# A change to a kernel

A Trainium2 kernel in raw Bass. Each change is traced through the code before it is run; then its result is given, and at the end why.

## The inputs

From the reference program:

~~~python
kernel_name = 'mk_cond_resid_d1_seqx_r2_14ba42'
~~~

The reference program's inputs, by name, type and shape:

~~~text
x: float32 [16, 512, 512]
cond_64: float32 [16, 64]
mask_BxS_bf1: bool [16, 512]
L0_cond_g_norm: float32 [512]
L0_cond_Wq: float32 [512, 1024]
L0_cond_Wkv: float32 [512, 128]
L0_cond_q_scale: float32 [64]
L0_cond_k_scale: float32 [64]
L0_cond_null_attn_bias: float32 [16]
L0_cond_w0: float32 [1, 512]
L0_cond_b0: float32 [512]
L0_cond_g0: float32 [512]
L0_cond_w1: float32 [512, 512]
L0_cond_b1: float32 [512]
L0_cond_g1: float32 [512]
L0_cond_w2: float32 [512, 16]
L0_cond_b2: float32 [16]
L0_cond_Wout: float32 [1024, 512]
L0_cond_g_out: float32 [512]
~~~

## The kernel

This version passes the check below. Parts that the changes do not touch are left out, as marked.

~~~python
import concourse.bass as bass
from concourse import mybir
# ... lines 3 to 9 stand in the diff
    P = 128
    B, S, D = x.shape
    NT = S // P
    TILES = B * NT
    DC = D // P
    DH = q_scale.shape[0]
    H = null_bias.shape[0]
    INNER = H * DH
    PAIRS = H // 2
    HALF = INNER // 2
    KVN = 2 * DH + H
    QUAD = 4
    TW = S + P
    SCALE, LN_EPS, L2_EPS = 8.0, 1e-5, 1e-12
# ... lines 24 to 30 stand in the diff
    with ctx:
        def sb(name, shape, dt=f32):
            return ctx.enter_context(nc.sbuf_tensor(name, shape, dt))
        def sem(name):
            return ctx.enter_context(nc.semaphore(name))
        wq_h, wq_l = sb("wq_h", [P, DC, INNER], f32r), sb("wq_l", [P, DC, INNER], f32r)
# ... lines 37 to 70 stand in the diff
        o_st, o_mv, o_ve, o_rs = sb("o_st", [P, 6]), sb("o_mv", [P, 2]), sb("o_ve", [P, 1]), sb("o_rs", [P, 1])
        g_norm_c, b2_c, v_null = sb("g_norm_c", [P, DC]), sb("b2_c", [H, 1]), sb("v_null", [P, 1])
        w2_sb, pos = sb("w2_sb", [P, DC, H]), sb("pos", [P, NT])
        s_st, s_mv, s_ve, s_rs = sb("s_st", [P, NT, 6]), sb("s_mv", [P, NT, 2]), sb("s_ve", [P, NT]), sb("s_rs", [P, NT])
        psum = [ctx.enter_context(nc.psum_tensor(f"bank{i}", [P, 512], f32)) for i in range(8)]
        score_bank, pT_bank, o_bank, m0, m1 = psum[0:SR], psum[SR:SR + 2], psum[5], psum[6], psum[7]
        x_loaded = [sem(f"x_loaded{i}") for i in range(4)]
        y_stored = [sem(f"y_stored{i}") for i in range(2)]
        mask_loaded = sem("mask_loaded")
        xT_made, kv_made, q_made, qT_made = sem("xT_made"), sem("kv_made"), sem("q_made"), sem("qT_made")
# ... lines 81 to 86 stand in the diff
        xTl_ready, norm2_done, norm2c_done, q_norm_done = sem("xTl_ready"), sem("norm2_done"), sem("norm2c_done"), sem("q_norm_done")
        k_norm_done, qTl_ready, kTl_ready, mask_ready = sem("k_norm_done"), sem("qTl_ready"), sem("kTl_ready"), sem("mask_ready")
        biased, null_d_done, den_done, rden_done = sem("biased"), sem("null_d_done"), sem("den_done"), sem("rden_done")
        pT_odd, oTl_ready = sem("pT_odd"), sem("oTl_ready")
        o_st_done, o_mv_done, o_ve_done, z_done, y_done = sem("o_st_done"), sem("o_mv_done"), sem("o_ve_done"), sem("z_done"), sem("y_done")
# ... lines 92 to 97 stand in the diff
        k_null_ve, k_null_rs, v_null_placed = sem("k_null_ve"), sem("k_null_rs"), sem("v_null_placed")
        mlp_link, mlp_ve, mlp_rs, mlp_affine = sem("mlp_link"), sem("mlp_ve"), sem("mlp_rs"), sem("mlp_affine")
        mlp_tanh, mlp_silu, hT_made, hT_ready, h2_made = sem("mlp_tanh"), sem("mlp_silu"), sem("hT_made"), sem("hT_ready"), sem("h2_made")
# ... lines 101 to 112 stand in the diff
        hT = probs[:, 16:20, :]
        mlp_h, mlp_w1, mlp_w0 = bias[:, 0:4, :], bias[:, 4:8, :], bias[:, 8, :]
        mlp_b, mlp_g = (bias[:, 9, :], bias[:, 11, :]), (bias[:, 10, :], bias[:, 12, :])
        tanh = [bias[:, 13 + i, :] for i in range(3)]
        block = ctx.enter_context(nc.Block())
        def need(eng, semaphore, value):
            if not isinstance(value, int) or value > 0:
                eng.wait_ge(semaphore, value)
# ... lines 121 to 124 left out
        def tile_of(b, j):
            return b * NT + j
        def real(b, j, offset=0):
            return not isinstance(b, int) or 0 <= b * NT + j + offset < TILES
        def where(b, j, offset):
            return b + (j + offset) // NT, (j + offset) % NT
# ... lines 131 to 143 left out
        def head_at(b, j, h, lag):
            off, hh = (h - lag) // H, (h - lag) % H
            bb, jj = where(b, j, off)
            return bb, jj, hh, real(b, j, off)
        def lo_half(eng, dst, src, hi):
            return eng.tensor_tensor(dst, src, hi.bitcast(f32), ALU.subtract)
        @block.sync
        def _(sp):
# ... lines 152 to 154 left out
            sp.dma_start(k_null, bcast(cond[0, :])).then_inc(dma_small, 16)
            sp.dma_start(qk_tmp[:, 0, :], bcast(q_scale)).then_inc(dma_small, 16)
            sp.dma_start(qk_tmp[:, 1, :], bcast(k_scale)).then_inc(dma_small, 16)
            for i in range(2):
                sp.dma_start(v_null[i * DH:(i + 1) * DH, :], cond[1, :].rearrange("(p a) -> p a", a=1)).then_inc(dma_small, 16)
# ... lines 160 to 167 left out
            sp.dma_start(wkv_f[:, :, 0:2 * DH], wkv.rearrange("(c p) n -> p c n", p=P)).then_inc(dma_wkv, 16)
# ... lines 169 to 172 left out
            sp.dma_start(table_dram, table).then_inc(table_stored, 16)
# ... lines 174 to 178 left out
            for i in range(4):
                hs = H // 4
                src = bass.AP(table_dram.tensor, i * hs * TW, [[1, P], [TW, hs], [1, S]])
                sp.dma_start(probs[:, i * hs:(i + 1) * hs, :], src).then_inc(table_back[i], 16)
            def step(b, j, h):
                if h == 0 and real(b, j, 3):
                    bb, jj = where(b, j, 3)
                    need_apart(sp, y_done, tile_of(bb, jj) - 4 + 1)
                    sp.dma_start(x_in[:, jj, :], x_v[bb, jj]).then_inc(x_loaded[jj], 16)
                if h == 0 and j == 2 and real(b, j, 2):
                    need_apart(sp, mask_ready, b + 1)
                    sp.dma_start(mask_u8[:], bcast(mask[b + 1, :])).then_inc(mask_loaded, 16)
                if h == H - 1 and real(b, j, -1):
                    bb, jj = where(b, j, -1)
                    need_apart(sp, y_done, tile_of(bb, jj) + 1)
# ... lines 194 to 198 left out
        def _(pe):
            pe.wait_ge(v_null_placed, 1)
            pe.wait_ge(dma_wout, 16)
            for p in range(PAIRS):
                last = nc.tensor.matmul(psum[7][0:H, :], v_null_sel[:, p, :], wout_stage[:, p, :], start=(p == 0), stop=(p == PAIRS - 1))
            last.then_inc(null_w_made, 1)
            pe.wait_ge(ident_made, 2)
            pe.wait_ge(dma_mlp, 7 * 16)
            for layer in range(2):
                pe.wait_ge(mlp_silu, NT * (layer + 1))
                if layer == 1:
                    pe.wait_ge(null_w_ready, 1)
                for c in range(DC):
                    for t in range(NT):
                        last = nc.tensor.transpose(psum[4 * layer + c][:, t * P:(t + 1) * P], mlp_h[:, t, c * P:(c + 1) * P], ident[:])
                    last.then_inc(hT_made, 1)
                pe.wait_ge(hT_ready, DC * (layer + 1))
                if layer == 0:
                    for t in range(NT):
                        for c in range(DC):
                            last = nc.tensor.matmul(psum[t][:], hT[:, c, t * P:(t + 1) * P], mlp_w1[:, c, :], start=(c == 0), stop=(c == DC - 1))
                        last.then_inc(h2_made, 1)
            for c in range(DC):
                last = nc.tensor.matmul(psum[0][0:H, :], w2_sb[:, c, :], hT[:, c, :], start=(c == 0), stop=(c == DC - 1))
            last.then_inc(table_made, 1)
            pe.wait_ge(table_ready, 1)
            for h in range(H):
                if h % 4 == 0:
                    pe.wait_ge(table_back[h // 4], 16)
                if h >= 8:
                    pe.wait_ge(bias_odd if h % 2 else bias_even, (h - 8) // 2 + 1)
                nc.tensor.matmul(psum[h % 8][:], flip[:], probs[:, h, :], start=True, stop=True).then_inc(flipped, 1)
# ... lines 231 to 236 stand in the diff
                return nc.tensor.matmul(dst, a_l, b_h, start=False, stop=last)
            def piece(b, j, h):
                up, (ub, uj) = real(b, j, 1), where(b, j, 1)
                U = tile_of(ub, uj)
                down, (ob, oj) = real(b, j, -1), where(b, j, -1)
# ... lines 242 to 283 stand in the diff
                    for p in range(PAIRS):
                        three(m1[:], oT_h[:, p, :], oT_l[:, p, :], wo_h[:, p, :], wo_l[:, p, :], p == 0, False)
                    nc.tensor.matmul(m1[:], null_pT[:], null_w[:], start=False, stop=True).then_inc(out_made, 1)
            def step(b, j, h):
                bb, jj, hh, there = head_at(b, j, h, LAG_T)
                if there:
                    s = tile_of(bb, jj) * H + hh
                    need(pe, scaled, tile_of(bb, jj) * PAIRS + hh // 2 + 1)
                    need(pe, pT_odd if hh % 2 else pT_even, tile_of(bb, jj) * PAIRS + hh // 2)
                    for k in range(jj + 1):
                        last = nc.tensor.transpose(pT_bank[hh % 2][:, k * P:(k + 1) * P], probs[:, hh, k * P:(k + 1) * P], ident[:])
                    last.then_inc(pT_made, 1)
                bb, jj, hh, there = head_at(b, j, h, LAG_V)
                if there and hh % 2:
                    T, m = tile_of(bb, jj), hh // 2
                    need(pe, pT_even, T * PAIRS + m + 1)
                    need(pe, pT_odd, T * PAIRS + m + 1)
                    if m == 0:
                        need(pe, v_copied, T + 1)
                    if m % 4 == 0:
                        need(pe, oTl_ready, 2 * T + m // 4)
                    c = (m % 4) * P
                    for k in range(jj + 1):
                        for i in range(2):
                            last = nc.tensor.matmul(o_bank[i * DH:(i + 1) * DH, c:c + P], v[:, k, :],
                                                    probs[:, TR + (hh - 1 + i) % PR, k * P:(k + 1) * P],
                                                    start=(k == 0), stop=(k == jj))
                    last.then_inc(pv_made, 1)
                piece(b, j, h)
                if real(b, j):
                    T, n = tile_of(b, j), (j + 1) * P
# ... lines 315 to 329 stand in the diff
            for t in range(NT):
                act.wait_ge(mlp_affine, t + 1)
                if t == 3:
                    act.wait_ge(mlp_silu, 1)
                nc.scalar.activation(tanh[t % 3], mlp_h[:, t, :], ACT.Tanh, scale=0.5).then_inc(mlp_tanh, 1)
            act.wait_ge(dma_wq, 16)
            act.wait_ge(dma_small, 9 * 16)
            for c in range(DC):
                nc.scalar.activation(wq_h[:, c, :], wq_stage[:, c, :], ACT.Copy, scale=g_norm_c[:, c:c + 1]).then_inc(wqh_made, 1)
            for layer in range(2):
                for c in range(DC):
                    act.wait_ge(hT_made, DC * layer + c + 1)
                    if layer == 1 and c == 0:
                        act.wait_ge(h2_made, NT)
                    nc.scalar.activation(hT[:, c, :], psum[4 * layer + c][:], ACT.Copy, scale=0.5).then_inc(hT_ready, 1)
                if layer == 0:
# ... lines 346 to 354 stand in the diff
                        act.wait_ge(mlp_affine, NT + t + 1)
                        act.wait_ge(mlp_silu, t + (2 if t < 3 else NT + 1 - 3))
                        nc.scalar.activation(tanh[(t + 1) % 3], mlp_h[:, t, :], ACT.Tanh, scale=0.5).then_inc(mlp_tanh, 1)
            for h in range(0, H, 2):
                act.wait_ge(flipped, h + 1)
                nc.scalar.activation(bias[:, h, :], psum[h % 8][:], ACT.Copy).then_inc(bias_even, 1)
            def step(b, j, h):
                bb, jj, hh, there = head_at(b, j, h, LAG_T)
                if there and hh % 2 == 0:
                    T = tile_of(bb, jj)
                    need(act, pT_made, T * H + hh + 1)
                    need(act, pv_made, T * PAIRS + hh // 2 - PR // 2 + 1)
                    n = (jj + 1) * P
                    nc.scalar.activation(probs[:, TR + hh % PR, 0:n], pT_bank[0][:, 0:n], ACT.Copy).then_inc(pT_even, 1)
                up, (ub, uj) = real(b, j, 1), where(b, j, 1)
# ... lines 370 to 395 stand in the diff
                        O = tile_of(ob, oj)
# ... lines 397 to 412 stand in the diff
                    nc.scalar.activation(probs[:, h, 0:n], probs[:, h, 0:n], ACT.Exp, bias=neg_max[:, j % 2, h:h + 1],
                                         scale=-1.0, accum_out=sums[:, j % 2, h:h + 1]).then_inc(exp_done, 1)
                    if h % QUAD == QUAD - 1:
                        q = slice(h - QUAD + 1, h + 1)
                        need(act, null_d_done, T * QUAD + h // QUAD + 1)
                        nc.scalar.activation(null_e[:, j % 2, q], null_d[:, j % 2, q], ACT.Exp).then_inc(null_e_done, 1)
            run(act, step)
        @block.vector
        def _(dve):
            linked = [0]
            def link(ins):
                linked[0] += 1
                ins.then_inc(mlp_link, 1)
# ... lines 426 to 431 stand in the diff
                link(nc.vector.tensor_copy(flat[rows, i:i + (PAIRS - 1) * (H + 2) + 1:H + 2], v_null[rows, :].to_broadcast([DH, PAIRS])))
            link(nc.vector.tensor_scalar(neg_null_bias[:], neg_null_bias[:], -1.0, None, ALU.mult))
            link(nc.vector.scalar_tensor_tensor(qk_scale[:], qk_tmp[:, 0, :], SCALE, qk_tmp[:, 1, :], ALU.mult, ALU.mult))
            nc.vector.tensor_tensor(k_null_sq, k_null, k_null, ALU.mult).then_inc(v_null_placed, 1)
            dve.wait_ge(v_null_placed, 1)
            link(nc.vector.tensor_reduce(norm2[:, 0, 0:1], k_null_sq, AX.X, ALU.add))
            nc.vector.tensor_scalar(norm2c[:, 0, 0:1], norm2[:, 0, 0:1], L2_EPS ** 2, None, ALU.max).then_inc(k_null_ve, 1)
            def layer_norm(layer):
                for t in range(NT):
                    link(nc.vector.bn_stats(s_st[:, t, :], mlp_h[:, t, :]))
                    link(nc.vector.bn_aggr(s_mv[:, t, :], s_st[:, t, :]))
                nc.vector.tensor_scalar(s_ve[:], s_mv[:, :, 1], LN_EPS, None, ALU.add).then_inc(mlp_ve, 1)
                dve.wait_ge(mlp_rs, layer + 1)
                for t in range(NT):
                    link(nc.vector.tensor_scalar(mlp_h[:, t, :], mlp_h[:, t, :], s_mv[:, t, 0:1], s_rs[:, t:t + 1], ALU.subtract, ALU.mult))
                    nc.vector.tensor_tensor(mlp_h[:, t, :], mlp_h[:, t, :], mlp_g[layer], ALU.mult).then_inc(mlp_affine, 1)
                for t in range(NT):
                    dve.wait_ge(mlp_tanh, NT * layer + t + 1)
                    nc.vector.scalar_tensor_tensor(mlp_h[:, t, :], tanh[(t + layer) % 3], 1.0, mlp_h[:, t, :], ALU.add, ALU.mult).then_inc(mlp_silu, 1)
            dve.wait_ge(dma_mlp, 7 * 16)
            dve.wait_ge(pos_made, 1)
            for t in range(NT):
                link(nc.vector.scalar_tensor_tensor(mlp_h[:, t, :], mlp_w0, pos[:, t:t + 1], mlp_b[0], ALU.mult, ALU.add))
            layer_norm(0)
            dve.wait_ge(k_null_rs, 1)
# ... lines 457 to 463 stand in the diff
                dve.wait_ge(wk_null, c + 1)
# ... lines 465 to 470 stand in the diff
            layer_norm(1)
            dve.wait_ge(woh_made, 1)
            lo_half(nc.vector, wo_l[:].rearrange("p c n -> p (c n)"), wout_stage.rearrange("p c n -> p (c n)"),
                    wo_h[:].rearrange("p c n -> p (c n)")).then_inc(dve_staged, 1)
            dve.wait_ge(table_made, 1)
            nc.vector.memset(table[:, S:TW], MASKED).then_inc(table_tail, 1)
            nc.vector.tensor_scalar(table[:, 0:S], psum[0][0:H, :], b2_c[:], None, ALU.add).then_inc(table_ready, 1)
            dve.wait_ge(wkh_made, DC)
            for c in range(DC):
                last = nc.vector.scalar_tensor_tensor(wk_l[:, c, :], wkv_f[:, c, :], g_norm_c[:, c:c + 1], wk_h[:, c, :], ALU.mult, ALU.subtract)
            last.then_inc(dve_staged, 1)
            for h in range(1, H, 2):
                dve.wait_ge(flipped, h + 1)
                nc.vector.tensor_copy(bias[:, h, :], psum[h % 8][:]).then_inc(bias_odd, 1)
            def step(b, j, h):
                bb, jj, hh, there = head_at(b, j, h, LAG_T)
                if there and hh % 2:
                    T = tile_of(bb, jj)
                    need(dve, pT_made, T * H + hh + 1)
                    need(dve, pv_made, T * PAIRS + hh // 2 - PR // 2 + 1)
                    n = (jj + 1) * P
                    nc.vector.tensor_copy(probs[:, TR + hh % PR, 0:n], pT_bank[1][:, 0:n]).then_inc(pT_odd, 1)
                up, (ub, uj) = real(b, j, 1), where(b, j, 1)
# ... lines 494 to 527 stand in the diff
                        need(dve, oTh_ready, 2 * tile_of(ob, oj) + grp + 1)
                        lo_half(nc.vector, oT_l[:, grp * 4:grp * 4 + 4, :].rearrange("p c n -> p (c n)"), o_bank[:],
                                oT_h[:, grp * 4:grp * 4 + 4, :].rearrange("p c n -> p (c n)")).then_inc(oTl_ready, 1)
                if real(b, j, 2):
                    lb, lj = where(b, j, 2)
                    L = tile_of(lb, lj)
# ... lines 534 to 540 left out
                    if h == 13:
                        need(dve, x_rs_done, L + 1)
                        need(dve, xT_made, L)
                        nc.vector.tensor_scalar(x_norm[:], x_in[:, lj, :], x_mv[:, 0:1], x_rs[:], ALU.subtract, ALU.mult).then_inc(x_norm_done, 1)
                ob, oj = where(b, j, -1)
                O = tile_of(ob, oj)
                if real(b, j, -1) and h == OUT_AT + 1:
                    need(dve, out_made, O + 1)
                    nc.vector.bn_stats(o_st[:], m1[:]).then_inc(o_st_done, 1)
                    need_apart(dve, o_st_done, O + 1)
                    nc.vector.bn_aggr(o_mv[:], o_st[:]).then_inc(o_mv_done, 1)
                    need(dve, o_mv_done, O + 1)
                    nc.vector.tensor_scalar(o_ve[:], o_mv[:, 1:2], LN_EPS, None, ALU.add).then_inc(o_ve_done, 1)
# ... lines 554 to 566 stand in the diff
                        need(dve, neg_null_s_done, T + 1)
                    need(dve, scores_made, T * H + h + 1)
                    need_apart(dve, pT_made, (T - 1) * H + h + 1)
                    nc.vector.tensor_tensor_reduce(out=probs[:, h, 0:n], in0=score_bank[(j * H + h) % SR][:, 0:n],
                                                   in1=bias[:, h, S - n:S], scale=-1.0,
                                                   scalar=neg_null_s[:, j % 2, h:h + 1], op0=ALU.add, op1=ALU.min,
                                                   accum_out=neg_max[:, j % 2, h:h + 1]).then_inc(biased, 1)
                    if h % QUAD == QUAD - 1:
                        q = slice(h - QUAD + 1, h + 1)
                        need(dve, biased, T * H + h + 1)
                        nc.vector.tensor_tensor(null_d[:, j % 2, q], neg_max[:, j % 2, q], neg_null_s[:, j % 2, q], ALU.subtract).then_inc(null_d_done, 1)
                qb, qj, qh, there = head_at(b, j, h, 1)
                if there and h % QUAD == 0:
                    Q = tile_of(qb, qj) * 4 + qh // QUAD
                    q = slice(qh - QUAD + 1, qh + 1)
                    need(dve, null_e_done, Q + 1)
                    nc.vector.tensor_tensor(den[:, qj % 2, q], sums[:, qj % 2, q], null_e[:, qj % 2, q], ALU.add).then_inc(den_done, 1)
                    need(dve, den_done, Q + 1)
                    nc.vector.reciprocal(rden[:, qj % 2, q], den[:, qj % 2, q]).then_inc(rden_done, 1)
                if real(b, j, -1) and h == OUT_AT + 2:
                    need(dve, z_done, O + 1)
                    need(dve, o_rs_done, O + 1)
                    nc.vector.scalar_tensor_tensor(y[:, oj % 2, :], y[:, oj % 2, :], o_rs[:], x_in[:, oj, :], ALU.mult, ALU.add).then_inc(y_done, 1)
            run(dve, step)
        @block.gpsimd
        def _(pool):
            nc.gpsimd.memset(v_null_sel, 0.0).then_inc(zeroed, 1)
# ... lines 594 to 603 stand in the diff
                                    pattern=[[1, P]], channel_multiplier=1).then_inc(ident_made, 1)
            pool.wait_ge(k_null_ve, 1)
            nc.gpsimd.tensor_tensor(rnorm[:, 0, 0:1], norm2c[:, 0, 0:1], neg_half[:, 0:1], ALU.pow).then_inc(k_null_rs, 1)
            for layer in range(2):
                pool.wait_ge(mlp_ve, layer + 1)
                nc.gpsimd.tensor_tensor(s_rs[:], s_ve[:], neg_half[:, 0:NT], ALU.pow).then_inc(mlp_rs, 1)
            def step(b, j, h):
                qb, qj, qh, there = head_at(b, j, h, 1)
                if there and h % QUAD == 0:
                    T, n = tile_of(qb, qj), (qj + 1) * P
                    need(pool, rden_done, T * 4 + qh // QUAD + 1)
                    for i in range(2):
                        lo = qh - 3 + 2 * i
                        nc.gpsimd.tensor_tensor(probs[:, lo:lo + 2, 0:n], probs[:, lo:lo + 2, 0:n],
                                                rden[:, qj % 2, lo:lo + 2].unsqueeze(2).to_broadcast([P, 2, n]), ALU.mult).then_inc(scaled, 1)
# ... lines 619 to 628 stand in the diff
                    need(pool, rnorm_done, U + 1)
                    nc.gpsimd.tensor_tensor(null_s[:], kv[:, uj % 2, 2 * DH:KVN], rnorm[:, uj % 2, 0:H], ALU.mult).then_inc(null_s_done, 1)
                    need(pool, null_s_done, U + 1)
                    nc.gpsimd.tensor_tensor(neg_null_s[:, uj % 2, :], neg_null_bias[:], null_s[:], ALU.subtract).then_inc(neg_null_s_done, 1)
                if real(b, j) and h == 10:
                    T = tile_of(b, j)
                    if j == 0:
                        need(pool, pv_made, T * PAIRS)
                    need_apart(pool, kv_copied, T + 1)
                    nc.gpsimd.tensor_copy(v[:, j, :], kv[:, j % 2, DH:2 * DH]).then_inc(v_copied, 1)
                if real(b, j, 2) and h == 11:
                    lb, lj = where(b, j, 2)
                    need(pool, x_ve_done, tile_of(lb, lj) + 1)
                    nc.gpsimd.tensor_tensor(x_rs[:], x_ve[:], neg_half[:, 0:1], ALU.pow).then_inc(x_rs_done, 1)
                if real(b, j, -1) and h == OUT_AT + 1:
                    ob, oj = where(b, j, -1)
                    need(pool, o_ve_done, tile_of(ob, oj) + 1)
# ... lines 646 to 650 left out
def kernel(**inputs):
# ... lines 652 to 656 left out
    for name in _INS:
        a = np.ascontiguousarray(inputs[name])
        if a.dtype == np.bool_:
            a = a.view(np.uint8)
        arrays[f"in_{name}"] = a
        args.append(nc.dram_tensor(f"in_{name}", a.shape, mybir.dt.from_np(a.dtype), kind="ExternalInput").ap())
    S, H = inputs['x'].shape[1], inputs['L0_cond_null_attn_bias'].shape[0]
    args.append(nc.dram_tensor("bias_table", (H, S + 128), mybir.dt.float32, kind="Internal").ap())
    args.append(nc.dram_tensor("out", inputs['x'].shape, mybir.dt.float32, kind="ExternalOutput").ap())
# ... lines 666 to 668 left out
~~~

## The check

Each version is built for the chip and then run in the instruction-level simulator with its race detector on. The run must end, and the outputs must be finite and agree with the reference within bounds. A version can fail by a data race, a semaphore race, a deadlock, NaN or inf, wrong values, a read of memory that it has not written, or a refusal by the build. The simulator fills memory that was never written with NaN and refuses most reads of bytes that still belong to an earlier tile.

## Change 1, to the kernel above

~~~diff
--- before.py
+++ after.py
@@ -3,7 +3,7 @@
 from contextlib import ExitStack
 def cond_attention_kernel(nc, x, cond, mask, g_norm, wq, wkv, q_scale, k_scale, null_bias,
                           w0, b0, g0, w1, b1, g1, w2, b2, wout, g_out, table_dram, out):
-    f32, f32r, bf16, u8 = mybir.dt.float32, mybir.dt.float32r, mybir.dt.bfloat16, mybir.dt.uint8
+    f32, f32r, u8 = mybir.dt.float32, mybir.dt.float32r, mybir.dt.uint8
     ALU = mybir.AluOpType
     ACT = mybir.ActivationFunctionType
     AX = mybir.AxisListType
@@ -24,7 +24,10 @@
     MASKED = -1.5e38
     LAG_T, LAG_V = 8, 10
     TR, PR, SR = 16, 4, 3
-    X_AT, KV_AT, Q0_AT, Q1_AT, QT0_AT, P0T_AT, QT1_AT, OUT_AT, KT_AT = 0, 2, 4, 5, 10, 11, 12, 13, 14
+    X_AT, KV_AT, Q_AT, NULL_AT, OUT_AT, KT_AT = 1, 3, (6, 7), 9, 11, 14
+    NORM_AT = Q_AT[1] + 3
+    QT_AT = (12, 0, 2, 4)
+    QT_TILE = (1, 0, 0, 0)
     x_v = x.rearrange("b (t p) d -> b t p d", p=P)
     out_v = out.rearrange("b (t p) d -> b t p d", p=P)
     ctx = ExitStack()
@@ -37,34 +40,34 @@
         wk_h, wk_l = sb("wk_h", [P, DC, KVN], f32r), sb("wk_l", [P, DC, KVN], f32r)
         wo_h, wo_l = sb("wo_h", [P, PAIRS, D], f32r), sb("wo_l", [P, PAIRS, D], f32r)
         bias = sb("bias", [P, H, S])
-        null_w = sb("null_w", [H, D])
+        null_w = sb("null_w", [96, D], f32r)
         ident, flip = sb("ident", [P, P]), sb("flip", [P, P])
         g_out_b = sb("g_out_b", [P, D])
         qk_scale = sb("qk_scale", [P, DH])
         neg_null_bias = sb("neg_null_bias", [P, H])
         neg_half = sb("neg_half", [P, H + 1])
-        ones64 = sb("ones64", [P, P], bf16)
         x_in = sb("x_in", [P, 4, D])
         x_norm = sb("x_norm", [P, D])
         xT_h, xT_l = sb("xT_h", [P, DC, P], f32r), sb("xT_l", [P, DC, P], f32r)
         kv = sb("kv", [P, 2, KVN])
-        squares = sb("squares", [P, 2, HALF])
+        q_raw = sb("q_raw", [P, INNER])
+        k_squares = sb("k_squares", [P, DH])
         norm2 = sb("norm2", [P, 2, H + 1])
         norm2c = sb("norm2c", [P, 2, H + 1])
         rnorm = sb("rnorm", [P, 2, H + 1])
-        q_norm = sb("q_norm", [P, INNER])
+        q_norm = sb("q_norm", [P, H // 2, 2, DH])
         k_norm = sb("k_norm", [P, 2, DH])
         null_s = sb("null_s", [P, H])
         neg_null_s = sb("neg_null_s", [P, 2, H])
-        qT_h, qT_l = sb("qT_h", [P, 2, PAIRS, P], f32r), sb("qT_l", [P, 2, PAIRS, P], f32r)
-        kT_h, kT_l = sb("kT_h", [P, S], f32r), sb("kT_l", [P, S], f32r)
+        q_hh, q_l1 = sb("q_hh", [P, H, P], f32r), sb("q_l1", [P, H, P], f32r)
+        k_hl, k_hm, k_h = sb("k_hl", [P, S], f32r), sb("k_hm", [P, S], f32r), sb("k_h", [P, P], f32r)
         v = sb("v", [P, NT, DH])
-        mask_u8, mask_b = sb("mask_u8", [P, S], u8), sb("mask_b", [P, S], bf16)
+        mask_u8 = sb("mask_u8", [P, S], u8)
         probs = sb("probs", [P, TR + PR, S])
         neg_max, sums, null_e = sb("neg_max", [P, 2, H]), sb("sums", [P, 2, H]), sb("null_e", [P, 2, H])
         null_d, den, rden = sb("null_d", [P, 2, H]), sb("den", [P, 2, H]), sb("rden", [P, 2, H])
-        null_p = sb("null_p", [P, 2, H])
-        null_pT = sb("null_pT", [H, P])
+        null_p = sb("null_p", [P, 2, 3, 32])
+        null_pT = sb("null_pT", [96, P], f32r)
         oT_h, oT_l = sb("oT_h", [P, PAIRS, P], f32r), sb("oT_l", [P, PAIRS, P], f32r)
         y = sb("y", [P, 2, D])
         x_st, x_mv, x_ve, x_rs = sb("x_st", [P, 6]), sb("x_mv", [P, 2]), sb("x_ve", [P, 1]), sb("x_rs", [P, 1])
@@ -81,6 +84,7 @@
         kT_made, null_pT_made, out_made = sem("kT_made"), sem("null_pT_made"), sem("out_made")
         scores_made, pT_made, pv_made = sem("scores_made"), sem("pT_made"), sem("pv_made")
         xTh_ready, kv_copied, k_sq, q_sq = sem("xTh_ready"), sem("kv_copied"), sem("k_sq"), sem("q_sq")
+        q_copied = sem("q_copied")
         qTh_ready, kTh_ready, null_pT_ready = sem("qTh_ready"), sem("kTh_ready"), sem("null_pT_ready")
         exp_done, null_e_done, pT_even, oTh_ready = sem("exp_done"), sem("null_e_done"), sem("pT_even"), sem("oTh_ready")
         x_st_done, x_mv_done, x_ve_done, x_norm_done = sem("x_st_done"), sem("x_mv_done"), sem("x_ve_done"), sem("x_norm_done")
@@ -92,6 +96,7 @@
         x_rs_done, rnorm_done, null_s_done, neg_null_s_done = sem("x_rs_done"), sem("rnorm_done"), sem("null_s_done"), sem("neg_null_s_done")
         scaled, null_p_done, v_copied, o_rs_done = sem("scaled"), sem("null_p_done"), sem("v_copied"), sem("o_rs_done")
         passed = sem("passed")
+        null_pT_hi = sem("null_pT_hi")
         dma_wq, dma_wout, dma_wkv, dma_small, dma_mlp = sem("dma_wq"), sem("dma_wout"), sem("dma_wkv"), sem("dma_small"), sem("dma_mlp")
         table_stored, table_back = sem("table_stored"), [sem(f"table_back{i}") for i in range(4)]
         zeroed, table_tail, ident_made, pos_made = sem("zeroed"), sem("table_tail"), sem("ident_made"), sem("pos_made")
@@ -101,12 +106,15 @@
         wqh_made, wkh_made, woh_made, wk_null = sem("wqh_made"), sem("wkh_made"), sem("woh_made"), sem("wk_null")
         dve_staged = sem("dve_staged")
         null_w_made, null_w_ready = sem("null_w_made"), sem("null_w_ready")
+        null_w_hi, null_w_lo = sem("null_w_hi"), sem("null_w_lo")
         table_made, table_ready = sem("table_made"), sem("table_ready")
         flipped, bias_even, bias_odd = sem("flipped"), sem("bias_even"), sem("bias_odd")
-        v_null_sel = q_norm[:, 0:PAIRS * H].rearrange("p (a h) -> p a h", a=PAIRS)
-        k_null, k_null_sq = q_norm[:, 512:512 + DH], q_norm[:, 576:576 + DH]
-        qk_tmp = q_norm[:, 640:640 + 2 * DH].rearrange("p (a d) -> p a d", a=2)
-        table = squares[0:H].rearrange("p a n -> p (a n)")[:, 0:TW]
+        q_norm_flat = q_norm[:].rearrange("p a b d -> p (a b d)")
+        v_null_sel = q_norm_flat[:, 0:PAIRS * H].rearrange("p (a h) -> p a h", a=PAIRS)
+        k_null, k_null_sq = q_norm_flat[:, 512:512 + DH], q_norm_flat[:, 576:576 + DH]
+        qk_tmp = q_norm_flat[:, 640:640 + 2 * DH].rearrange("p (a d) -> p a d", a=2)
+        table = q_raw[0:H, 0:TW]
+        null_w_tmp = x_norm[0:H, :]
         wkv_f = y[:].rearrange("p a n -> p (a n)")[:, 0:DC * KVN].rearrange("p (c n) -> p c n", c=DC)
         wq_stage = probs[:, 0:8, :].rearrange("p (c a) n -> p c (a n)", c=DC)
         wout_stage = probs[:, 8:16, :]
@@ -231,6 +239,8 @@
             pe.wait_ge(bias_even, H // 2)
             pe.wait_ge(bias_odd, H // 2)
             pe.wait_ge(dve_staged, 3)
+            pe.wait_ge(null_w_ready, 1)
+            pe.wait_ge(zeroed, 6)
             def three(dst, a_h, a_l, b_h, b_l, first, last):
                 nc.tensor.matmul(dst, a_h, b_h, start=first, stop=False)
                 nc.tensor.matmul(dst, a_h, b_l, start=False, stop=False)
@@ -242,42 +252,47 @@
                 O = tile_of(ob, oj)
                 if h == X_AT and up:
                     need(pe, x_norm_done, U + 1)
-                    need(pe, kTl_ready, U)
+                    need(pe, z_done, U - 2)
                     for c in range(DC):
-                        last = nc.tensor.transpose(m0[:, c * P:(c + 1) * P], x_norm[:, c * P:(c + 1) * P], ident[:])
+                        last = nc.tensor.transpose(m1[:, c * P:(c + 1) * P], x_norm[:, c * P:(c + 1) * P], ident[:])
                     last.then_inc(xT_made, 1)
                 if h == KV_AT and up:
                     need(pe, xTl_ready, U + 1)
-                    need(pe, z_done, U - 2)
                     for c in range(DC):
                         last = three(m1[:, 0:KVN], xT_h[:, c, :], xT_l[:, c, :], wk_h[:, c, :], wk_l[:, c, :], c == 0, c == DC - 1)
                     last.then_inc(kv_made, 1)
-                for half, at, bank in ((0, Q0_AT, m0), (1, Q1_AT, m1)):
-                    if h == at and up:
+                for half, bank in ((0, m0), (1, m1)):
+                    if h == Q_AT[half] and up:
                         if half:
                             need(pe, kv_copied, U + 1)
+                        else:
+                            need(pe, qTl_ready, 4 * U)
                         cols = slice(half * HALF, (half + 1) * HALF)
                         for c in range(DC):
                             last = three(bank[:], xT_h[:, c, :], xT_l[:, c, :], wq_h[:, c, cols], wq_l[:, c, cols], c == 0, c == DC - 1)
                         last.then_inc(q_made, 1)
-                for half, at in ((0, QT0_AT), (1, QT1_AT)):
-                    if h == at and up:
-                        need(pe, q_norm_done, 2 * U + 2)
-                        if half:
-                            need(pe, qTl_ready, 2 * U + 1)
-                        for i in range(PAIRS // 2):
-                            c = half * HALF + i * P
-                            last = nc.tensor.transpose(m0[:, i * P:(i + 1) * P], q_norm[:, c:c + P], ident[:])
+                for i in range(4):
+                    if h == QT_AT[i] and real(b, j, QT_TILE[i]):
+                        V = tile_of(*where(b, j, QT_TILE[i]))
+                        need(pe, q_norm_done, 2 * V + i // 2 + 1)
+                        if i == 0:
+                            need(pe, norm2_done, 2 * V + 1)
+                        elif i == 1:
+                            need(pe, kTl_ready, V + 1)
+                        else:
+                            need(pe, qTl_ready, 4 * V + i)
+                        for k in range(4):
+                            last = nc.tensor.transpose(m0[:, k * P:(k + 1) * P], q_norm[:, (i % 2) * 4 + k].rearrange("p a d -> p (a d)"), ident[:])
                         last.then_inc(qT_made, 1)
                 if h == KT_AT and up:
                     need(pe, k_norm_done, U + 1)
-                    need(pe, qTl_ready, 2 * U + 2)
+                    need(pe, qTl_ready, 4 * U + 1)
                     nc.tensor.transpose(m0[:, 0:P], k_norm[:].rearrange("p a d -> p (a d)"), ident[:]).then_inc(kT_made, 1)
-                if h == P0T_AT and down:
+                if h == NULL_AT and down:
                     need(pe, null_p_done, 4 * O + 4)
                     if up:
-                        need(pe, q_norm_done, 2 * U + 2)
-                    nc.tensor.transpose(m1[0:H, 0:P], null_p[:, oj % 2, :], ident[:]).then_inc(null_pT_made, 1)
+                        need(pe, norm2_done, 2 * U + 2)
+                    nc.tensor.transpose(m1[0:96, 0:P], null_p[:, oj % 2].rearrange("p a h -> p (a h)"), ident[:]).then_inc(null_pT_made, 1)
                 if h == OUT_AT and down:
                     need(pe, null_pT_ready, O + 1)
                     need(pe, oTl_ready, 2 * O + 2)
@@ -315,15 +330,13 @@
                     if h == 0:
                         need(pe, kTl_ready, T + 1)
                         need(pe, mask_ready, b + 1)
-                    if h % 8 == 0:
-                        need(pe, qTl_ready, 2 * T + h // 8 + 1)
+                    if h % QUAD == 0:
+                        need(pe, qTl_ready, 4 * T + h // QUAD + 1)
                     before = ring_before(j * H + h, SR)
                     need(pe, biased, b * NT * H + before + 1)
                     bank = score_bank[(j * H + h) % SR]
-                    rows = slice((h % 2) * DH, (h % 2 + 1) * DH)
-                    nc.tensor.matmul(bank[:, 0:n], ones64[rows, :], mask_b[rows, 0:n], start=True, stop=False)
-                    three(bank[:, 0:n], qT_h[rows, j % 2, h // 2, :], qT_l[rows, j % 2, h // 2, :],
-                          kT_h[rows, 0:n], kT_l[rows, 0:n], False, True).then_inc(scores_made, 1)
+                    nc.tensor.matmul(bank[:, 0:n], q_hh[:, h, :], k_hl[:, 0:n], start=True, stop=False)
+                    nc.tensor.matmul(bank[:, 0:n], q_l1[:, h, :], k_hm[:, 0:n], start=False, stop=True).then_inc(scores_made, 1)
             run(pe, step)
         @block.scalar
         def _(act):
@@ -346,9 +359,13 @@
                     act.wait_ge(dma_wout, 16)
                     nc.scalar.activation(wo_h[:].rearrange("p c n -> p (c n)"), wout_stage.rearrange("p c n -> p (c n)"), ACT.Copy).then_inc(woh_made, 1)
                     act.wait_ge(null_w_made, 1)
-                    nc.scalar.activation(null_w[:], psum[7][0:H, :], ACT.Copy).then_inc(null_w_ready, 1)
+                    act.wait_ge(zeroed, 6)
+                    for i in range(2):
+                        nc.scalar.activation(null_w[32 * i:32 * i + H, :], psum[7][0:H, :], ACT.Copy).then_inc(null_w_hi, 1)
                     act.wait_ge(wk_null, DC)
                     act.wait_ge(dma_wkv, 16)
+                    act.wait_ge(null_w_lo, 1)
+                    nc.scalar.activation(null_w[64:64 + H, :], null_w_tmp, ACT.Copy).then_inc(null_w_ready, 1)
                     for c in range(DC):
                         nc.scalar.activation(wk_h[:, c, :], wkv_f[:, c, :], ACT.Copy, scale=g_norm_c[:, c:c + 1]).then_inc(wkh_made, 1)
                     for t in range(NT):
@@ -370,26 +387,27 @@
                 U = tile_of(ub, uj)
                 if up and h == X_AT + 1:
                     need(act, xT_made, U + 1)
-                    nc.scalar.activation(xT_h[:].rearrange("p c n -> p (c n)"), m0[:], ACT.Copy).then_inc(xTh_ready, 1)
+                    nc.scalar.activation(xT_h[:].rearrange("p c n -> p (c n)"), m1[:], ACT.Copy).then_inc(xTh_ready, 1)
                 if up and h == KV_AT + 1:
                     need(act, kv_made, U + 1)
                     need(act, v_copied, U - 1)
                     nc.scalar.activation(kv[:, uj % 2, :], m1[:, 0:KVN], ACT.Copy).then_inc(kv_copied, 1)
                     need(act, kv_copied, U + 1)
-                    nc.scalar.activation(squares[:, 0, 0:DH], kv[:, uj % 2, 0:DH], ACT.Square,
+                    nc.scalar.activation(k_squares[:], kv[:, uj % 2, 0:DH], ACT.Square,
                                          accum_out=norm2[:, uj % 2, H:H + 1]).then_inc(k_sq, 1)
-                for half, at, bank in ((0, Q0_AT, m0), (1, Q1_AT, m1)):
-                    if up and h == at + 1:
+                for half, bank in ((0, m0), (1, m1)):
+                    if up and h == Q_AT[half] + 1:
                         need(act, q_made, 2 * U + half + 1)
-                        need(act, norm2_done, 2 * U + half - 1)
-                        if half == 0:
-                            need(act, k_sq, U + 1)
-                        nc.scalar.activation(squares[:, half, :], bank[:], ACT.Square).then_inc(q_sq, 1)
-                for half, at in ((0, QT0_AT), (1, QT1_AT)):
-                    if up and h == at + 1:
-                        need(act, qT_made, 2 * U + half + 1)
-                        need(act, scores_made, (U - 1) * H)
-                        nc.scalar.activation(qT_h[:, uj % 2, half * 4:half * 4 + 4, :].rearrange("p c n -> p (c n)"), m0[:], ACT.Copy).then_inc(qTh_ready, 1)
+                        need(act, q_norm_done, 2 * U)
+                        nc.scalar.activation(q_raw[:, half * HALF:(half + 1) * HALF], bank[:], ACT.Copy).then_inc(q_copied, 1)
+                        need(act, q_copied, 2 * U + half + 1)
+                        nc.scalar.activation(bank[:], bank[:], ACT.Square).then_inc(q_sq, 1)
+                for i in range(4):
+                    if h == QT_AT[i] + 1 and real(b, j, QT_TILE[i]):
+                        V = tile_of(*where(b, j, QT_TILE[i]))
+                        need(act, qT_made, 4 * V + i + 1)
+                        need(act, scores_made, (V - 1) * H + 4 * i + 4)
+                        nc.scalar.activation(q_hh[:, 4 * i:4 * i + 4, :].rearrange("p c n -> p (c n)"), m0[:], ACT.Copy).then_inc(qTh_ready, 1)
                 for grp, at in ((0, 2), (1, 10)):
                     if real(b, j, -1) and h == at:
                         ob, oj = where(b, j, -1)
@@ -397,16 +415,18 @@
                         need(act, pv_made, O * PAIRS + 4 * grp + 4)
                         need(act, out_made, O)
                         nc.scalar.activation(oT_h[:, grp * 4:grp * 4 + 4, :].rearrange("p c n -> p (c n)"), o_bank[:], ACT.Copy).then_inc(oTh_ready, 1)
-                if real(b, j, -1) and h == P0T_AT + 1:
+                if real(b, j, -1) and h == NULL_AT + 1:
                     ob, oj = where(b, j, -1)
                     need(act, null_pT_made, tile_of(ob, oj) + 1)
                     need(act, out_made, tile_of(ob, oj))
-                    nc.scalar.activation(null_pT[:], m1[0:H, 0:P], ACT.Copy).then_inc(null_pT_ready, 1)
+                    nc.scalar.activation(null_pT[:], m1[0:96, 0:P], ACT.Copy).then_inc(null_pT_hi, 1)
                 if up and h == KT_AT + 1:
                     need(act, kT_made, U + 1)
                     if uj == 0:
                         need(act, scores_made, U * H)
-                    nc.scalar.activation(kT_h[:, uj * P:(uj + 1) * P], m0[:, 0:P], ACT.Copy).then_inc(kTh_ready, 1)
+                    nc.scalar.activation(k_h[:], m0[:, 0:P], ACT.Copy)
+                    nc.scalar.activation(k_hm[0:DH, uj * P:(uj + 1) * P], m0[0:DH, 0:P], ACT.Copy)
+                    nc.scalar.activation(k_hl[0:DH, uj * P:(uj + 1) * P], m0[0:DH, 0:P], ACT.Copy).then_inc(kTh_ready, 1)
                 if real(b, j):
                     T, n = tile_of(b, j), (j + 1) * P
                     need(act, biased, T * H + h + 1)
@@ -426,6 +446,7 @@
                 dve.wait_ge(mlp_link, linked[0])
             dve.wait_ge(dma_small, 9 * 16)
             dve.wait_ge(zeroed, 1)
+            link(nc.vector.memset(q_l1[DH:P].bitcast(f32), 1.0 / DH))
             for i in range(2):
                 rows = slice(i * DH, (i + 1) * DH)
                 flat = v_null_sel.rearrange("p a h -> p (a h)")
@@ -457,7 +478,7 @@
             link(nc.vector.scalar_tensor_tensor(k_null, k_null, rnorm[:, 0, 0:1], qk_scale[:], ALU.mult, ALU.mult))
             dve.wait_ge(dma_wq, 16)
             for c in range(DC):
-                both = squares[:].rearrange("p a n -> p (a n)").rearrange("p (h d) -> p h d", d=DH)
+                both = q_raw[:].rearrange("p (h d) -> p h d", d=DH)
                 link(nc.vector.tensor_tensor(both, wq_stage[:, c, :].rearrange("p (h d) -> p h d", d=DH),
                                              k_null.unsqueeze(1).to_broadcast([P, H, DH]), ALU.mult))
                 nc.vector.tensor_reduce(wkv_f[:, c, 2 * DH:KVN], both, AX.X, ALU.add).then_inc(wk_null, 1)
@@ -465,6 +486,8 @@
                 dve.wait_ge(wqh_made, c + 1)
                 last = nc.vector.scalar_tensor_tensor(wq_l[:, c, :], wq_stage[:, c, :], g_norm_c[:, c:c + 1], wq_h[:, c, :], ALU.mult, ALU.subtract)
             last.then_inc(dve_staged, 1)
+            dve.wait_ge(null_w_hi, 2)
+            lo_half(nc.vector, null_w_tmp, psum[7][0:H, :], null_w[0:H, :]).then_inc(null_w_lo, 1)
             for t in range(NT):
                 dve.wait_ge(h2_made, t + 1)
                 link(nc.vector.tensor_tensor(mlp_h[:, t, :], psum[t][:], mlp_b[1], ALU.add))
@@ -494,34 +517,42 @@
                 U = tile_of(ub, uj)
                 if up and h == X_AT + 1:
                     need(dve, xTh_ready, U + 1)
-                    lo_half(nc.vector, xT_l[:].rearrange("p c n -> p (c n)"), m0[:], xT_h[:].rearrange("p c n -> p (c n)")).then_inc(xTl_ready, 1)
-                for half, at in ((0, Q0_AT), (1, Q1_AT)):
-                    if up and h == at + 2:
+                    lo_half(nc.vector, xT_l[:].rearrange("p c n -> p (c n)"), m1[:], xT_h[:].rearrange("p c n -> p (c n)")).then_inc(xTl_ready, 1)
+                for half, bank in ((0, m0), (1, m1)):
+                    if up and h == Q_AT[half] + 2:
                         need(dve, q_sq, 2 * U + half + 1)
                         nc.vector.tensor_reduce(norm2[:, uj % 2, half * 8:half * 8 + 8],
-                                                squares[:, half, :].rearrange("p (a d) -> p a d", d=DH),
+                                                bank[:].rearrange("p (a d) -> p a d", d=DH),
                                                 AX.X, ALU.add).then_inc(norm2_done, 1)
-                if up and h == Q1_AT + 2:
+                if up and h == Q_AT[1] + 2:
                     need(dve, norm2_done, 2 * U + 2)
                     need(dve, k_sq, U + 1)
                     nc.vector.tensor_scalar(norm2c[:, uj % 2, :], norm2[:, uj % 2, :], L2_EPS ** 2, None, ALU.max).then_inc(norm2c_done, 1)
-                if up and h == QT0_AT - 1:
+                def norm_queries(V, vj, half):
+                    r = rnorm[:, vj % 2, half * 8:half * 8 + 8]
+                    for i in range(2):
+                        last = nc.vector.tensor_tensor(q_norm[:, :, i, :],
+                                                       q_raw[:, half * HALF:(half + 1) * HALF].rearrange("p (a d) -> p a d", d=DH),
+                                                       r.unsqueeze(2).to_broadcast([P, 8, DH]), ALU.mult)
+                    last.then_inc(q_norm_done, 1)
+                if up and h == NORM_AT:
                     need(dve, rnorm_done, U + 1)
-                    need(dve, qT_made, 2 * U)
-                    for half, bank in ((0, m0), (1, m1)):
-                        r = rnorm[:, uj % 2, half * 8:half * 8 + 8].unsqueeze(2).to_broadcast([P, 8, DH])
-                        nc.vector.tensor_tensor(q_norm[:, half * HALF:(half + 1) * HALF].rearrange("p (a d) -> p a d", d=DH),
-                                                bank[:].rearrange("p (a d) -> p a d", d=DH), r, ALU.mult).then_inc(q_norm_done, 1)
+                    need(dve, qT_made, 4 * U)
+                    norm_queries(U, uj, 0)
                     need(dve, kT_made, U)
                     need(dve, kv_copied, U + 1)
                     nc.vector.scalar_tensor_tensor(k_norm[:], kv[:, uj % 2, 0:DH].unsqueeze(1).to_broadcast([P, 2, DH]),
                                                    rnorm[:, uj % 2, H:H + 1], qk_scale[:].unsqueeze(1).to_broadcast([P, 2, DH]),
                                                    ALU.mult, ALU.mult).then_inc(k_norm_done, 1)
-                for half, at in ((0, QT0_AT), (1, QT1_AT)):
-                    if up and h == at + 1:
-                        need(dve, qTh_ready, 2 * U + half + 1)
-                        lo_half(nc.vector, qT_l[:, uj % 2, half * 4:half * 4 + 4, :].rearrange("p c n -> p (c n)"), m0[:],
-                                qT_h[:, uj % 2, half * 4:half * 4 + 4, :].rearrange("p c n -> p (c n)")).then_inc(qTl_ready, 1)
+                for i in range(4):
+                    if h == QT_AT[i] + 1 and real(b, j, QT_TILE[i]):
+                        vb, vj = where(b, j, QT_TILE[i])
+                        V = tile_of(vb, vj)
+                        need(dve, qTh_ready, 4 * V + i + 1)
+                        lo_half(nc.vector, q_l1[0:DH, 4 * i:4 * i + 4, :].rearrange("p c n -> p (c n)"), m0[0:DH, :],
+                                q_hh[0:DH, 4 * i:4 * i + 4, :].rearrange("p c n -> p (c n)")).then_inc(qTl_ready, 1)
+                        if i == 1:
+                            norm_queries(V, vj, 1)
                 for grp, at in ((0, 2), (1, 10)):
                     if real(b, j, -1) and h == at:
                         ob, oj = where(b, j, -1)
@@ -554,13 +585,17 @@
                 if real(b, j, -1) and h == OUT_AT + 2:
                     need(dve, y_stored[oj % 2], 16 * (ob * (NT // 2) + oj // 2))
                     nc.vector.scalar_tensor_tensor(y[:, oj % 2, :], m1[:], o_mv[:, 0:1], g_out_b[:], ALU.subtract, ALU.mult).then_inc(z_done, 1)
+                if real(b, j, -1) and h == NULL_AT + 1:
+                    ob, oj = where(b, j, -1)
+                    need(dve, null_pT_hi, tile_of(ob, oj) + 1)
+                    lo_half(nc.vector, null_pT[32:64, :], m1[32:64, 0:P], null_pT[32:64, :]).then_inc(null_pT_ready, 1)
                 if up and h == KT_AT + 1:
                     if uj == 0:
                         need(dve, mask_loaded, 16 * (ub + 1))
                         need(dve, scores_made, U * H)
-                        nc.vector.tensor_scalar(mask_b[:], mask_u8[:], 1.0, -MASKED, ALU.subtract, ALU.mult).then_inc(mask_ready, 1)
+                        nc.vector.tensor_scalar(k_hm[DH:P, :], mask_u8[DH:P, :], 1.0, -MASKED, ALU.subtract, ALU.mult).then_inc(mask_ready, 1)
                     need(dve, kTh_ready, U + 1)
-                    lo_half(nc.vector, kT_l[:, uj * P:(uj + 1) * P], m0[:, 0:P], kT_h[:, uj * P:(uj + 1) * P]).then_inc(kTl_ready, 1)
+                    lo_half(nc.vector, k_hl[DH:P, uj * P:(uj + 1) * P], m0[DH:P, 0:P], k_h[DH:P, :]).then_inc(kTl_ready, 1)
                 if real(b, j):
                     T, n = tile_of(b, j), (j + 1) * P
                     if h == 0:
@@ -594,10 +629,11 @@
             nc.gpsimd.memset(ident[:], 0.0).then_inc(zeroed, 1)
             nc.gpsimd.memset(flip[:], 0.0).then_inc(zeroed, 1)
             nc.gpsimd.memset(neg_half[:], -0.5).then_inc(zeroed, 1)
-            nc.gpsimd.memset(ones64[:], 1.0 / DH).then_inc(zeroed, 1)
+            nc.gpsimd.memset(null_p[:], 0.0).then_inc(zeroed, 1)
+            nc.gpsimd.memset(null_w[:].bitcast(f32), 0.0).then_inc(zeroed, 1)
             nc.gpsimd.iota(pos[:], pattern=[[-P, NT]], base=S - 1, channel_multiplier=-1,
                            allow_small_or_imprecise_dtypes=True).then_inc(pos_made, 1)
-            pool.wait_ge(zeroed, 5)
+            pool.wait_ge(zeroed, 6)
             nc.gpsimd.affine_select(out=ident[:], in_=ident[:], compare_op=ALU.not_equal, fill=1.0, base=0,
                                     pattern=[[-1, P]], channel_multiplier=1).then_inc(ident_made, 1)
             nc.gpsimd.affine_select(out=flip[:], in_=flip[:], compare_op=ALU.not_equal, fill=1.0, base=1 - P,
@@ -619,10 +655,11 @@
                         if i == 0:
                             q = slice(qh - 3, qh + 1)
                             need(pool, null_pT_made, T - 1)
-                            nc.gpsimd.tensor_tensor(null_p[:, qj % 2, q], null_e[:, qj % 2, q], rden[:, qj % 2, q], ALU.mult).then_inc(null_p_done, 1)
+                            nc.gpsimd.tensor_tensor(null_p[:, qj % 2, :, q], null_e[:, qj % 2, q].unsqueeze(1).to_broadcast([P, 3, QUAD]),
+                                                    rden[:, qj % 2, q].unsqueeze(1).to_broadcast([P, 3, QUAD]), ALU.mult).then_inc(null_p_done, 1)
                 up, (ub, uj) = real(b, j, 1), where(b, j, 1)
                 U = tile_of(ub, uj)
-                if up and h == Q1_AT + 2:
+                if up and h == Q_AT[1] + 2:
                     need(pool, norm2c_done, U + 1)
                     nc.gpsimd.tensor_tensor(rnorm[:, uj % 2, :], norm2c[:, uj % 2, :], neg_half[:], ALU.pow).then_inc(rnorm_done, 1)
                     need(pool, kv_copied, U + 1)
~~~

### Trace

1. The diff, hunk by hunk.
 - Names: `bf16` goes. Schedule: `Q_AT=(6,7)`, `NULL_AT=9`, `NORM_AT=10`, `QT_AT=(12,0,2,4)`, X in m1.
 - Buffers: `null_w` [96,D] f32r, `q_raw`, `k_squares`, `q_norm` as [P,8,2,64], `q_hh`/`q_l1`, `k_hl`/`k_hm`/`k_h`, `null_p`, `null_pT`; `ones64`, `mask_b`, `squares` go.
 - Semaphores: `q_copied`, `null_pT_hi`, `null_w_hi`, `null_w_lo`.
 - Aliases: `table` and `both` in `q_raw`, `null_w_tmp` in `x_norm`, staging in `q_norm_flat`.
 - PE: pieces on m0/m1, null transpose of 96 columns, two-matmul scores.
 - ACT: `null_w` in three blocks, `q_raw` copy, Square in PSUM, split q and k.
 - DVE: `q_l1` memset, low halves, `norm_queries`, mask into `k_hm`.
 - Pool: two new memsets, `zeroed` to 6, threefold `null_p`.

2. Space. H=16, DH=64, D=512, S=512 fit the layouts. Main items per partition: wq 32768, wk 4608, wo 32768, bias 32768, probs 40960, q_hh/q_l1 16384, x_in 8192, oT 8192, q_raw 4096, q_norm 4096, y 4096, xT 4096, k_hl/k_hm/k_h 4608; sum 197632. The rest: null_w 2048, ident/flip 1024, g_out_b 2048, x_norm 2048, kv 1152, k_norm 512, v 1024, mask 512, null_p 768, null_pT 512 make 11648; small tiles come to about 2548. The total is about 211828, near 212300 with 32-byte padding, against about 208 KiB in the Trainium skill's SBUF page. Net growth is 256+512+640−1024−256 = 128 bytes. It fits.

3. Setup of `null_w`. Pool increments `zeroed` for v_null_sel, ident, flip, neg_half, null_p and null_w: six. ACT waits `zeroed, 6`, copies psum[7][0:16] to rows 0 and 32 (`null_w_hi`=2). DVE waits 2 and writes `null_w_tmp`; ACT waits `null_w_lo, 1`, writes row 64 and raises `null_w_ready`. Could this cycle? DVE's path before that wait needs `wk_null` products, `wqh_made` and layer 0, all issued by ACT or PE earlier; ACT's `wk_null, DC` precedes DVE's wait. No cycle. PE reuses psum[7] in layer 1 only after `null_w_ready`, which follows DVE's read.

4. Can later users hit the aliases too soon? `x_norm` is rewritten by DVE after `wkh_made, DC`, which ACT raises after reading `null_w_tmp`. `q_raw` as `table` (640 of 1024 columns) is overwritten by ACT only after `flipped`, hence after `table_back`, which the round trip needs. `v_null_sel` ends at 128, k_null and k_null_sq at 512..640, qk_tmp at 640..768, within 1024.

5. Scores. `q_norm` repeats each head in both 64-column halves, so the transpose puts q in rows 0:64 and 64:128. First matmul: q_h·k_h + q_h·k_l. Second: q_l·k_h + 64·(1/64)·mask. These are the former three products and the mask. `start=True` is on the first only. Mask is −1.5e38 or 0; with a masked bias the sum is −3e38, finite. Rows 64:128 of `q_l1` come from `memset(q_l1[DH:P].bitcast(f32), 1.0 / DH)`, which later writes to `[0:DH]` spare; `dve_staged` at PE follows it.

6. Do pieces reach the right heads? `(i % 2) * 4 + k` with half `i // 2`: i=0 heads 0–3, i=1 heads 4–7, i=2 heads 8–11, i=3 heads 12–15. Score h=4 waits `4T+2`, made at h=1; h=8 waits 4T+3, at h=3; h=12 waits 4T+4, at h=5. Head 0 uses i=0 from h=13 of the step before.

7. Overwrites of single-buffered q. ACT for i waits `scores_made, (V - 1) * H + 4 * i + 4`, exactly the previous tile's last reader of those four heads. DVE's `q_l1` write follows `qTh_ready`, so it inherits this. `norm_queries(V, vj, 1)` overwrites `q_norm` after `qTh_ready 4V+2`, so after transposes 0 and 1. Half 0 of tile U waits `qT_made, 4U`. `q_raw` is rewritten only after `q_norm_done, 2U`, both halves of U−1. rnorm alternates by parity. All hold for V=0, where low waits vanish, and for a middle V=5 (20, 21, 22...).

8. Bank m0. Order: Q half 0 (waits qTl 4U), i=0 (norm2_done 2V+1), KT (qTl 4U+1), i=1 (kTl V+1), i=2 (qTl 4V+2), i=3 (qTl 4V+3), then Q of the next tile (4V+4). Every write follows DVE's last read, and DVE reads after ACT. ACT's Square writes the bank after `q_copied`; DVE reduces after `q_sq`. The PSUM page permits 4-byte ACT writes there.

9. Bank m1. X waits `z_done, U-2`; KV waits `xTl_ready`; Q half 1 waits `kv_copied`; NULL waits `norm2_done 2U+2`; OUT waits `null_pT_ready`. At step 0, U=1, nothing waits norm2 explicitly: is X over m1 unguarded? `x_norm_done 2` is raised by DVE at h=13, behind its h=9 reduction in FIFO order. When `up` is false NULL waits only null_p_done: this needs rden_done of the last quad, which DVE issues in the following step's h=0, after z at h=13. Ordered.

10. Null product. `null_p` is zero outside 16 columns of each 32 and PE waits `zeroed, 6`. null_pT rows are hi, lo, hi against `null_w` hi, hi, lo. DVE writes rows 32:64 after `null_pT_hi`; ACT overwrites after `out_made`. The Pool slot reuse waits `null_pT_made, T-1`. Start partitions 0, 32, 64 are quadrant starts; DVE has one PSUM and one SBUF input.

11. Keys. `k_h` for U is rewritten after kT_made U+1, which follows qTl 4U+1, issued by DVE after the lo_half of U−1. ACT's three copies share one increment on the last; the Trainium skill gives ScalarE a strict FIFO queue. Columns uj·128 onward are unread by tile U−1 (n = uj·128); at uj==0 both engines wait `scores_made, U*H`. Mask rows 64:128 of `k_hm` are guarded by `mask_ready`.

12. Deadlock over one step: PE h=2 needs DVE h=1; PE h=9 needs DVE h=9 norm2, which needs only PE h=7 and scores through h=8; PE h=11 needs DVE h=10, which needs ACT h=10 and PE h=9, plus Pool h=9; PE h=0 needs DVE h=15, whose waits end at PE scores of h=15 already issued. No cycle. The body of `run` and `need_apart` is left out.

13. Legality of f32-viewed memsets into f32r tiles: zeros and 1/64 are exact; whether the builder demands an f32r-typed producer for a f32r operand, the Trainium skill does not say. That is the remaining doubt.

14. Weighing: no fault was met. The riskiest new access is the single-buffered `q_hh` overwrite by ACT, closed by `need(act, scores_made, (V - 1) * H + 4 * i + 4)`; next the m1 reuse by X, closed by `need(pe, z_done, U - 2)` with x_norm_done. The forecast is a pass, with a builder refusal over the f32r producers as the chief alternative.

Verdict before the run: it passes the check (chance of passing: 77 in 100).

### Result

The version passed the check.

## Why change 1 passed

A near version failed with a data race:

~~~text
RaceCondition: Serialization hazard (Pool instruction with Q7 core 4 writing SBUF partitions 64-79 then Pool instruction with Q7 core 0 writing SBUF partitions 64-79): the earlier instruction is Pool instruction #8 and engine Pool is only synchronized with Pool instructions through #4 when the current instruction issues; two Q7 cores both reading, or both writing, the same 16 SBUF partitions at the same time can corrupt data and hang the Pool engine (seen on trn2 hardware). Make the Pool engine wait for the earlier instruction's completion before it issues the current one.
Earlier instruction:
[cut]
~~~

From that version to this one (the hunks that bear on the fault; 5 others are left out):

~~~diff
--- before.py
+++ after.py
@@ -447,4 +447,5 @@
             dve.wait_ge(dma_small, 9 * 16)
             dve.wait_ge(zeroed, 1)
+            link(nc.vector.memset(q_l1[DH:P].bitcast(f32), 1.0 / DH))
             for i in range(2):
                 rows = slice(i * DH, (i + 1) * DH)
@@ -630,10 +630,9 @@
             nc.gpsimd.memset(flip[:], 0.0).then_inc(zeroed, 1)
             nc.gpsimd.memset(neg_half[:], -0.5).then_inc(zeroed, 1)
-            nc.gpsimd.memset(q_l1[DH:P].bitcast(f32), 1.0 / DH).then_inc(zeroed, 1)
             nc.gpsimd.memset(null_p[:], 0.0).then_inc(zeroed, 1)
             nc.gpsimd.memset(null_w[:].bitcast(f32), 0.0).then_inc(zeroed, 1)
             nc.gpsimd.iota(pos[:], pattern=[[-P, NT]], base=S - 1, channel_multiplier=-1,
                            allow_small_or_imprecise_dtypes=True).then_inc(pos_made, 1)
-            pool.wait_ge(zeroed, 7)
+            pool.wait_ge(zeroed, 6)
             nc.gpsimd.affine_select(out=ident[:], in_=ident[:], compare_op=ALU.not_equal, fill=1.0, base=0,
                                     pattern=[[-1, P]], channel_multiplier=1).then_inc(ident_made, 1)
~~~

The constant rows of `q_l1` are the delicate place. They occupy partitions 64 to 127, and the passing version writes them with `link(nc.vector.memset(q_l1[DH:P].bitcast(f32), 1.0 / DH))` on the Vector engine.

The near version wrote the same rows with `nc.gpsimd.memset(q_l1[DH:P].bitcast(f32), 1.0 / DH)`. The settled rule counts Q7 cores from the operand's start partition, so there core 0 takes partitions 64-79. In a Pool memset starting at 0 and reaching past row 79, core 4 takes them.

The message says core 4 wrote 64-79, then core 0 did, with Pool synchronized only through #4 when the earlier was #8. The core 0 side must be the `q_l1` memset, the one printed Pool operand starting at 64. The core 4 side is likely `nc.gpsimd.memset(neg_half[:], -0.5)` just before it; the message is cut. No wait stands between them; `pool.wait_ge(zeroed, 7)` comes later.

The full-range neighbours also stand in the passing version. With every printed Pool operand there starting at partition 0, each 16-partition group belongs to one core. The GPSIMD page states that consecutive Pool instructions are no barrier between cores.

On a chip. No chip run of this version is shown, and a pass in the simulator leaves that open.

The trace in hindsight. The forecast was right. Step 5 came nearest: it quotes the `q_l1` memset and places `dve_staged` before PE's reads. It did not weigh the engine choice, and no step checked Pool start partitions, so the near version's risk went unnamed.

Step 9's "nothing waits norm2 explicitly" holds for PE but is too wide: at h=9 of the step with U=0, `need(dve, norm2_done, 2 * U + 2)` makes DVE wait for 2, before `x_norm_done` reaches 2 at h=13. Its ordering conclusion stands.

Recounted, step 2's sums hold: 197632, 11648, 2548, total 211828, growth 128.

Step 3 is false in "all issued by ACT or PE earlier": DVE raises `wk_null` itself, and layer 0 takes `mlp_rs` from Pool. Neither closes a cycle.

Step 12 is false in "needs only PE h=7 and scores through h=8": DVE's h=9 opens with `need(dve, pT_made, T * H + hh + 1)` for hh=1, which PE raises in its own h=9 before `piece(b, j, h)`, so there is still no cycle. Step 12 rests partly on the omitted `run` and `need_apart`. The result settles step 13's doubt about the f32-viewed memsets for the checked build.

To carry over. When a Pool instruction is added whose operand starts at a partition other than 0, count its Q7 cores from that start and look for a completion wait between it and neighbouring Pool instructions on the same partitions.
